# A change to a kernel

A Trainium2 kernel in raw Bass. Each change is traced through the code before it is run; then its result is given, and at the end why.

## The inputs

From the reference program:

~~~python
kernel_name = 'mk_xattn_ffn_d2_seqx_r4_72fc23'
~~~

The reference program's inputs, by name, type and shape:

~~~text
x: float32 [4, 512, 256]
ctx_1024: float32 [4, 512, 256]
L0_xattn_Wq: float32 [256, 256]
L0_xattn_bq: float32 [256]
L0_xattn_Wk: float32 [256, 256]
L0_xattn_bk: float32 [256]
L0_xattn_Wv: float32 [256, 256]
L0_xattn_bv: float32 [256]
L0_xattn_Wo: float32 [256, 256]
L0_xattn_bo: float32 [256]
L0_ffn_W_up: float32 [1024, 256]
L0_ffn_W_down: float32 [256, 1024]
L0_ffn_W_q: float32 [512, 256]
L0_ffn_keys: float32 [4, 64, 2, 64]
L0_ffn_down_embed: float32 [1024, 256]
L0_ffn_up_embed: float32 [1024, 256]
L1_xattn_Wq: float32 [256, 256]
L1_xattn_Wk: float32 [256, 256]
L1_xattn_Wv: float32 [256, 256]
L1_ffn_ln_gamma: float32 [256]
L1_ffn_ln_beta: float32 [256]
L1_ffn_gate_w: float32 [8, 256]
L1_ffn_w1: float32 [8, 512, 256]
L1_ffn_w2: float32 [8, 256, 512]
~~~

## The kernel

This version passes the check below. Parts that the changes do not touch are left out, as marked.

~~~python
from contextlib import ExitStack
import numpy as np
import concourse.bass as bass
from concourse import mybir
ALU = mybir.AluOpType
ACT = mybir.ActivationFunctionType
AX = mybir.AxisListType.X
F32 = mybir.dt.float32
F32R = mybir.dt.float32r
F16 = mybir.dt.float16
U32 = mybir.dt.uint32
P = 128
B, T, D = 4, 512, 256
TT, KC = T // P, D // P
H, DH = 16, 16
HG = 4
NG = H // HG
NU = NG * TT
SCALE = DH ** -0.5
SLOTS = 3
SROWS, MROW = 96, 96
BROW = 3 * DH
BIAS = 0.1
LEAD = 6
FF = 1024
FC = FF // P
NE = 1024
EC = NE // P
RH, NK, RD, TOPK = 4, 64, 64, 8
NX = NE // NK
TROWS = 96
R_LOGIT, R_THR = NK + NX, NK + NX + 1
DELTA = 2.0 ** -22
ME, MF = 8, 512
MC = MF // P
EPS = 1e-5
def shape_constants():
# ... lines 38 to 49 left out
    sel = np.zeros((TROWS, EC, 2, P), np.float32)
# ... lines 51 to 53 left out
        sel[R_LOGIT, c, 0, i] = 1
        sel[R_THR, c, 1, i] = 1
    return {
        "c_ident": np.eye(P, dtype=np.float32),
        "c_neg": -np.float32(BIAS) * np.eye(P, dtype=np.float32),
        "c_dist": np.abs(i[:, None] - i[None, :]).astype(np.float32),
        "c_kb": kb, "c_qb": qb,
        "c_sel": sel.reshape(TROWS, -1),
    }
class Own:
    def __init__(self, eng, sem, n, b):
        self.eng, self.sem, self.n, self.b, self.k = eng, sem, n, b, 0
    def __call__(self, ins):
        ins.then_inc(self.sem, 1)
        self.k += 1
    def wait(self, alone=False):
        self.eng.wait_ge(self.sem, self.b * self.n + self.k)
        if alone:
            self.eng.nop(nofuse=True)
    def close(self):
        assert self.k == self.n, (self.k, self.n)
def build(nc, a, out):
    ctx = ExitStack()
    with ctx:
        sb = lambda name, shape, dt=F32: ctx.enter_context(nc.sbuf_tensor(name, shape, dt))
        sem = lambda name: ctx.enter_context(nc.semaphore(name))
        wq = [sb(f"wq{l}", [P, KC, D]) for l in range(2)]
        wk = [sb(f"wk{l}", [P, KC, D]) for l in range(2)]
# ... lines 82 to 84 left out
        wdown_e = sb("wdown_e", [P, KC, NE])
# ... lines 86 to 91 left out
        bqk = sb("bqk", [P, 2, KC])
# ... lines 93 to 95 left out
        ident = sb("ident", [P, P])
# ... lines 97 to 99 left out
        sel = sb("sel", [TROWS, EC, 2, P], F32R)
        kb_c = sb("kb_c", [16, T], F32R)
# ... lines 102 to 106 left out
        xnT = sb("xnT", [P, KC, T])
        ctxT = sb("ctxT", [P, KC, T])
        v_aug = sb("v_aug", [P, TT, H, 32])
        split = sb("split", [P, 4, KC * T], F32R)
        pt = sb("pt", [P, 8, T])
        moe_w = sb("moe_w", [P, 2, 2 * MC * D])
        oT = sb("oT", [P, T])
        stack_q = [sb(f"stack_q{s}", [MROW + 1, HG, T], F32R) for s in range(SLOTS)]
        stack_k = [sb(f"stack_k{s}", [MROW + 1, HG, T], F32R) for s in range(SLOTS)]
        negmax = sb("negmax", [P, 2, HG * TT])
        m_sb = sb("m_sb", [HG * TT, 2, P], F32R)
        rec = sb("rec", [P, TT, HG])
# ... lines 119 to 133 left out
        hdc = sb("hdc", [P, TT])
        wc = sb("wc", [P, TT])
# ... lines 136 to 142 left out
        simcat = moe_w[:, 0, :].rearrange("p (t h c) -> p t h c", t=TT, h=RH)
        s64 = moe_w[:, 1, 0:1024].rearrange("p (a c) -> p a c", c=64)
        e64 = moe_w[:, 1, 1024:2048].rearrange("p (a c) -> p a c", c=64)
        tr = split[0:TROWS, :, :].rearrange("p s (h t) -> p (s h) t", h=2)
        pexp = [pt[:, i, :] for i in range(3)]
        pv_b = [pt[:, 3 + i, :] for i in range(3)]
        pth = [pt[:, 6 + i, :] for i in range(2)]
        qf, kf = pt[:, 0:2, :], pt[:, 2:4, :]
# ... lines 151 to 154 left out
        w2b = [moe_w[:, s, 1024:2048].rearrange("p (k f) -> p k f", k=MC) for s in range(2)]
        st_sel = pt[0:TROWS, 0:4, :].rearrange("p a b -> p (a b)")
# ... lines 157 to 161 left out
        ps = ctx.enter_context(nc.psum_tensor("ps", [P, 8, 512], F32))
        s_w = sem("weights_in"); s_ci = sem("consts_in")
        s_conv = sem("consts_ready"); s_ms = sem("memsets_done"); s_wret_ps = sem("wret_psum")
# ... lines 165 to 170 left out
        s_qk = sem("qk_psum"); s_qkf = sem("qk_float")
        s_split = sem("qk_split")
        s_v = sem("v_psum"); s_va = sem("v_ready")
        s_stk = [sem(f"stack_in{s}") for s in range(SLOTS)]
        slot_turn = lambda n: (len(range(n % SLOTS, 2 * NG, SLOTS)), n // SLOTS)
        s_s = sem("scores_psum"); s_red = sem("max_reduced")
# ... lines 177 to 189 left out
        s_c64 = sem("pairs_masked"); s_wc = sem("clamped_weight")
        s_row = sem("sim_rows_ready"); s_tt = sem("sim_turned")
        s_th = sem("sim_hi"); s_tl = sem("sim_lo")
        s_hd = sem("hd_psum"); s_hdc = sem("hd_copied")
        s_l = sem("logit_psum"); s_m = sem("mask_psum")
        s_pe = sem("p_exp"); s_pm = sem("p_masked")
        s_u = sem("u_ready"); s_t = sem("tanh_ready"); s_g = sem("gated")
        s_acc = sem("expert_weights"); s_yu = sem("y_up")
        s_gp = sem("gate_logits_psum"); s_gm = sem("gate_shifted"); s_ge = sem("gate_exp")
        s_mw = [sem(f"moe_weights_in{i}") for i in range(2)]
        s_mu = sem("moe_up_psum"); s_mg = sem("moe_gelu")
        s_md = sem("moe_down_psum"); s_ma = sem("moe_added")
        s_o = sem("out_stored")
        s_own = sem("dve_own"); s_owni = sem("dve_own_init")
        NW = 25
        NCI = 6
        STK = 16 * (6 * HG + 1)
        block = ctx.enter_context(nc.Block())
        @block.sync
        def _(sp):
            for dst, src in (
                (st_kb, a["c_kb"]), (st_qb, a["c_qb"]), (st_neg, a["c_neg"]), (st_dist, a["c_dist"]),
                (ident[:], a["c_ident"]), (st_sel, a["c_sel"]),
            ):
                sp.dma_start(dst, src).then_inc(s_ci, 16)
            kcut = lambda w: w.rearrange("(k p) n -> p k n", p=P)
            row = lambda v: v.rearrange("(a n) -> a n", a=1).broadcast_to([P, D])
# ... lines 217 to 227 left out
            ):
                sp.dma_start(dst, src).then_inc(s_w, 16)
                n += 1
            sp.wait_ge(s_conv, 4)
            for s in range(SLOTS):
                sp.dma_start(stack_k[s][BROW:BROW + 16, :, :].bitcast(F32),
                             kb_c[:, :].bitcast(F32).unsqueeze(1).broadcast_to([16, HG, T])).then_inc(s_kbin, 16)
            assert n == 21
            with sp.Fori(0, B) as b:
                def wait(s, value):
                    sp.wait_ge(s, value)
                    sp.nop(nofuse=True)
                if True:
                    sp.dma_start(x_in[:], a["x"][b].rearrange("(t p) d -> p t d", p=P)).then_inc(s_x, 16)
                    sp.dma_start(ctx_in[:], a["ctx"][b].rearrange("(t p) d -> p t d", p=P)).then_inc(s_ctx, 16)
                def load_stack(L, g):
                    n = NG * L + g
                    s = n % SLOTS
                    if g == 0:
                        wait(s_split, b * 4 + 2 * L + 2)
                    if n >= SLOTS:
                        wait(s_st, b * 64 + 8 * (n - SLOTS) + 8)
                    for j in range(HG):
                        h = HG * g + j
                        r, m = DH * (h % 8), h // 8
                        part = lambda i: split[r:r + DH, i, m * T:(m + 1) * T].bitcast(F32)
                        for r0, dst, i in ((0, stack_q, 0), (DH, stack_q, 1), (2 * DH, stack_q, 0),
                                           (0, stack_k, 2), (DH, stack_k, 2), (2 * DH, stack_k, 3)):
                            sp.dma_start(dst[s][r0:r0 + DH, j, :].bitcast(F32), part(i)).then_inc(s_stk[s], 16)
                    sp.dma_start(stack_q[s][BROW:BROW + 16, :, :].bitcast(F32),
                                 qb_c[:, L, :].bitcast(F32).unsqueeze(1).broadcast_to([16, HG, T])).then_inc(s_stk[s], 16)
                def load_max(L, g):
                    n = NG * L + g
                    wait(s_mc, b * 8 + n + 1)
                    sp.dma_start(stack_q[n % SLOTS][MROW:MROW + 1, :, :].bitcast(F32),
                                 m_sb[:, n % 2, :].bitcast(F32)).then_inc(s_mr[n % 2], 16)
# ... lines 264 to 267 left out
                for e in range(ME):
                    s = e % 2
                    if e >= 2:
                        wait(s_md, b * 32 + 4 * (e - 2) + 4)
                    sp.dma_start(w1b[s], a["w1"][e].rearrange("(k p) f -> p k f", p=P)).then_inc(s_mw[s], 16)
                    sp.dma_start(w2b[s], a["w2"][e].rearrange("(k p) f -> p k f", p=P)).then_inc(s_mw[s], 16)
                wait(s_yu, b * 8 + 8)
        @block.gpsimd
        def _(pool):
            fills = [(ones[:], 1.0), (v_aug[:], 0.0), (v_aug[:, :, :, DH:DH + 1], 1.0)]
            for s in range(SLOTS):
                fills += [(stack_q[s][64:96, :, :].bitcast(F32), 0.0), (stack_k[s][64:96, :, :].bitcast(F32), 0.0),
                          (stack_k[s][MROW:MROW + 1, :, :].bitcast(F32), 1.0)]
            for i, (dst, value) in enumerate(fills):
                if i:
                    pool.wait_ge(s_ms, i)
                pool.memset(dst, value).then_inc(s_ms, 1)
            pool.wait_ge(s_ms, 12)
            with pool.Fori(0, B) as b:
                pool.wait_ge(s_w, 16 * 21)
                pool.wait_ge(s_ln, b * 4 + 1)
                pool.tensor_tensor(x_in[:], x_in[:], bo_bc[:].unsqueeze(1).broadcast_to([P, TT, D]), ALU.add).then_inc(s_xb, 1)
                for q in range(EC * RH):
                    c = q // RH
                    pool.wait_ge(s_pm, b * 32 + q + 1)
                    if q % RH == 0:
                        pool.wait_ge(s_hdc, b * 8 + c + 1)
                    if q >= 3:
                        pool.wait_ge(s_g, b * 32 + q - 2)
                    pool.tensor_tensor(pv_b[q % 3], pexp[q % 3], hdT[:, c % 2, :], ALU.mult).then_inc(s_u, 1)
                pool.wait_ge(s_ma, b * 32 + 32)
                pool.dma_start(out[b].rearrange("(t p) d -> p t d", p=P), x_tok[:]).then_inc(s_o, 16)
                pool.wait_ge(s_o, b * 16 + 16)
        @block.scalar
        def _(act):
            with act.Fori(0, B) as b:
                def sqrt(i):
                    act.wait_ge(s_lnv, b * 5 + i + 1)
                    act.activation(sd[:], ve[:], ACT.Sqrt).then_inc(s_lnd, 1)
                def turned(i, dst, bank):
                    act.wait_ge(s_tr, b * 6 + i + 1)
                    act.copy(dst, ps[:, bank, :]).then_inc(s_tra, 1)
                def project(L):
                    for i in range(4):
                        which, m = divmod(i, 2)
                        act.wait_ge(s_qk, b * 8 + 4 * L + i + 1)
                        dst = (qf, kf)[which][:, m, :]
                        scale = (SCALE, 1.0)[which]
                        if L == 0:
                            act.activation(dst, ps[:, i, :], ACT.Identity, bias=bqk[:, which, m:m + 1], scale=scale).then_inc(s_qkf, 1)
                        else:
                            act.activation(dst, ps[:, i, :], ACT.Relu, scale=scale).then_inc(s_qkf, 1)
                    if L == 1:
                        for t in range(TT):
                            act.wait_ge(s_v, b * 8 + 4 + t + 1)
                            act.activation(v_aug[:, t, :, 0:DH], ps[:, 4 + t, 0:D].rearrange("p (h c) -> p h c", c=DH),
                                           ACT.Relu).then_inc(s_va, 1)
                def attend(L):
                    for u in range(-LEAD, NU + 1):
                        v = u + LEAD
                        if 0 <= u < NU:
                            if u >= 2:
                                act.wait_ge(s_pv, b * 32 + NU * L + u - 1)
                            for half in range(2):
                                act.wait_ge(s_st, b * 64 + 2 * (NU * L + u) + half + 1)
                                act.activation(pt[:, 4 * (u % 2) + 2 * half:4 * (u % 2) + 2 * half + 2, :],
                                               ps[:, 2 + 2 * half:4 + 2 * half, :], ACT.Exp).then_inc(s_e, 1)
                        if v > 0 and v % 4 == 0 and v <= NU:
                            n = NG * L + v // 4 - 1
                            act.wait_ge(s_mt, b * 8 + n + 1)
                            if n >= 2:
                                act.wait_ge(s_mr[n % 2], b * 64 + 16 * (n // 2))
                            act.copy(m_sb[:, n % 2, :], ps[0:HG * TT, 7, 0:P]).then_inc(s_mc, 1)
                        if u > 0 and u % 4 == 0:
                            n = NG * L + u // 4 - 1
                            act.wait_ge(s_pv, b * 32 + 4 * n + 4)
                            if n >= 1:
                                act.wait_ge(s_ot, b * 8 + n)
                            act.copy(oT[:], ps[:, 6, :]).then_inc(s_oT, 1)
                sqrt(0)
                turned(0, ctxT[:, 0, :], 2)
                turned(1, xnT[:, 0, :], 0)
                if True:
                    act.wait_ge(s_conv, 5)
                project(0)
                attend(0)
                turned(2, xnT[:, 0, :], 0)
                sqrt(1)
# ... lines 356 to 370 left out
                act.wait_ge(s_a64, b + 1)
                act.activation(e64, e64, ACT.Exp).then_inc(s_x64, 1)
                for h in range(RH):
                    act.wait_ge(s_tt, b * 4 + h + 1)
                    act.copy(tr[:, 2 * h, :], ps[0:TROWS, 2 + h, :]).then_inc(s_th, 1)
                act.wait_ge(s_c64, b + 1)
                for t in range(TT):
                    cols = e64[:, RH * t:RH * (t + 1), :]
                    act.activation(cols, cols, ACT.Silu, scale=hdc[:, t:t + 1], accum_out=wc[:, t:t + 1]).then_inc(s_wc, 1)
                for q in range(EC * RH + 2):
                    c, h = divmod(q, RH)
                    if q < EC * RH:
                        if h == 0:
                            act.wait_ge(s_hd, b * 8 + c + 1)
                            if c >= 2:
                                act.wait_ge(s_u, b * 32 + RH * (c - 1))
                            act.activation(hdT[:, c % 2, :], ps[:, c % 2, :], ACT.Copy, scale=0.5).then_inc(s_hdc, 1)
                        act.wait_ge(s_l, b * 32 + q + 1)
                        if q >= 3:
                            act.wait_ge(s_u, b * 32 + q - 2)
                        act.activation(pexp[q % 3], ps[:, 2 + q % 2, :], ACT.Exp).then_inc(s_pe, 1)
                    if q >= 2:
                        act.wait_ge(s_u, b * 32 + q - 1)
                        if q >= 4:
                            act.wait_ge(s_g, b * 32 + q - 3)
                        act.activation(pth[q % 2], pv_b[(q - 2) % 3], ACT.Tanh).then_inc(s_t, 1)
                sqrt(2)
                turned(4, xnT[:, 0, :], 0)
                project(1)
                attend(1)
                sqrt(3)
                turned(5, xnT[:, 0, :], 0)
# ... lines 403 to 412 left out
        def _(pe):
            def turn(bank, src, rows=P):
                for k in range(KC):
                    for t in range(TT):
                        ins = pe.transpose(ps[:, bank + k, t * P:(t + 1) * P], src[:, t, k * P:(k + 1) * P], ident[:])
                return ins
# ... lines 419 to 431 left out
                for k in range(KC):
                    ins = pe.matmul(ps[:, 2 + i, 0:ME], ones[:], src[:, k, :], start=(k == 0), stop=(k == KC - 1))
            ins.then_inc(s_wret_ps, 1)
            pe.wait_ge(s_ms, 12)
            pe.wait_ge(s_kbin, 16 * SLOTS)
            pe.wait_ge(s_conv, 5)
            pe.wait_ge(s_wret, 1)
            with pe.Fori(0, B) as b:
                def turned(i):
                    pe.wait_ge(s_tra, b * 6 + i + 1)
                    pe.wait_ge(s_trd, b * 6 + i + 1)
                def project(L):
                    for i in range(4):
                        which, m = divmod(i, 2)
                        w, src = ((wq, wk)[which][L], (xnT, ctxT)[which])
                        for k in range(KC):
                            ins = pe.matmul(ps[:, i, :], w[:, k, m * P:(m + 1) * P], src[:, k, :], start=(k == 0), stop=(k == KC - 1))
                        ins.then_inc(s_qk, 1)
                    for t in range(TT):
                        for k in range(KC):
                            ins = pe.matmul(ps[:, 4 + t, 0:D], ctxT[:, k, t * P:(t + 1) * P], wv[L][:, k, :], start=(k == 0), stop=(k == KC - 1))
                        ins.then_inc(s_v, 1)
                    pe.wait_ge(s_va, b * 8 + 4 * L + 4)
                def attend(L):
                    for u in range(-LEAD, NU + 2):
                        v = u + LEAD
                        if 0 <= u < NU:
                            g, c = divmod(u, TT)
                            n = NG * L + g
                            s = n % SLOTS
                            if c == 0:
                                pe.wait_ge(s_mr[n % 2], b * 64 + 16 * (n // 2 + 1))
                            for half in range(2):
                                if u:
                                    pe.wait_ge(s_e, b * 64 + 2 * (NU * L + u - 1) + half + 1)
                                for j in (2 * half, 2 * half + 1):
                                    ins = pe.matmul(ps[:, 2 + j, :], stack_k[s][0:MROW + 1, j, c * P:(c + 1) * P],
                                                    stack_q[s][0:MROW + 1, j, :], start=True, stop=(L == 1))
                                    if L == 0:
                                        for i in range(2):
                                            ins = pe.matmul(ps[:, 2 + j, c * P:(c + 1) * P], neg16[:, i, :], dist16[:], start=False, stop=(i == 1))
                                ins.then_inc(s_st, 1)
                        if 0 <= v < NU:
                            g, j = divmod(v, HG)
                            n = NG * L + g
                            s = n % SLOTS
                            if j == 0:
                                per, before = slot_turn(n)
                                pe.wait_ge(s_stk[s], b * (per * STK) + (before + 1) * STK)
                            for t in range(TT):
                                r = 64 * L + 4 * v + t
                                if 4 * v + t >= 2:
                                    pe.wait_ge(s_red, b * 128 + r - 1)
                                pe.matmul(ps[:, t % 2, :], stack_q[s][0:SROWS, j, t * P:(t + 1) * P],
                                          stack_k[s][0:SROWS, j, :], start=True, stop=True).then_inc(s_s, 1)
                        if 1 <= u <= NU:
                            g, c = divmod(u - 1, TT)
                            n = NG * L + g
                            pe.wait_ge(s_e, b * 64 + 2 * (NU * L + u - 1) + 2)
                            if c == 0 and n:
                                pe.wait_ge(s_oT, b * 8 + n)
                            for j in range(HG):
                                ins = pe.matmul(ps[32 * j:32 * j + 32, 6, :], v_aug[:, c, HG * g + j, :],
                                                pt[:, 4 * ((u - 1) % 2) + j, :], start=(c == 0), stop=(c == TT - 1))
                            ins.then_inc(s_pv, 1)
                        if v > 0 and v % 4 == 0 and v <= NU:
                            n = NG * L + v // 4 - 1
                            pe.wait_ge(s_red, b * 128 + 16 * (n + 1))
                            if n - NG * L >= 2:
                                pe.wait_ge(s_on, b * 8 + n - 1)
                            pe.transpose(ps[0:HG * TT, 7, 0:P], negmax[:, n % 2, :], ident[:]).then_inc(s_mt, 1)
                        if u >= 5 and u % 4 == 1:
                            n = NG * L + (u - 5) // 4
                            pe.wait_ge(s_oT, b * 8 + n + 1)
                            if n >= 1:
                                pe.wait_ge(s_on, b * 8 + n)
                            pe.wait_ge(s_mc, b * 8 + min(NG * L + NG, n + 2))
                            for t in range(TT):
                                ins = pe.transpose(ps[:, 7, t * P:(t + 1) * P], oT[:, t * P:(t + 1) * P], ident[:])
                            ins.then_inc(s_ot, 1)
                pe.wait_ge(s_ctx, b * 16 + 16)
                turn(2, ctx_in).then_inc(s_tr, 1)
                pe.wait_ge(s_ln, b * 4 + 1)
                turn(0, xn).then_inc(s_tr, 1)
                turned(0)
                turned(1)
                project(0)
                attend(0)
                pe.wait_ge(s_on, b * 8 + 4)
                turn(0, xn).then_inc(s_tr, 1)
# ... lines 522 to 537 left out
                def add_y(lhs, rhs, first):
                    for t in range(TT):
                        ins = pe.matmul(ps[:, 6 + t // 2, (t % 2) * D:(t % 2 + 1) * D], lhs[:, t * P:(t + 1) * P], rhs,
                                        start=(first and t % 2 == 0), stop=True, skip_group_check=True)
                    return ins
# ... lines 543 to 558 left out
                    ins.then_inc(s_tt, 1)
                pe.wait_ge(s_th, b * 4 + 4)
                pe.wait_ge(s_tl, b * 4 + 4)
                for c in range(EC + 1):
                    if c < EC:
                        if c >= 2:
                            pe.wait_ge(s_hdc, b * 8 + c - 1)
                        for k in range(KC):
                            ins = pe.matmul(ps[:, c % 2, :], wdown_e[:, k, c * P:(c + 1) * P], xnT[:, k, :], start=(k == 0), stop=(k == KC - 1))
                        ins.then_inc(s_hd, 1)
                        for h in range(RH):
                            q = RH * c + h
                            if q >= 2:
                                pe.wait_ge(s_pe, b * 32 + q - 1)
                            for i in range(2):
                                ins = pe.matmul(ps[:, 2 + q % 2, :], sel[:, c, 0, :], tr[:, 2 * h + i, :], start=(i == 0), stop=(i == 1))
                            ins.then_inc(s_l, 1)
                            if q >= 2:
                                pe.wait_ge(s_pm, b * 32 + q - 1)
                            for i in range(2):
                                ins = pe.matmul(ps[:, 4 + q % 2, :], sel[:, c, 1, :], tr[:, 2 * h + i, :], start=(i == 0), stop=(i == 1))
                            ins.then_inc(s_m, 1)
                    if c >= 1:
                        pe.wait_ge(s_acc, b * 8 + c)
                        add_y(acc[:, (c - 1) % 2, :], wup_e[:, c - 1, :], False).then_inc(s_yu, 1)
                pe.wait_ge(s_ln, b * 4 + 3)
                turn(0, xn).then_inc(s_tr, 1)
                turned(4)
                project(1)
                attend(1)
                pe.wait_ge(s_ln, b * 4 + 4)
                turn(0, xn).then_inc(s_tr, 1)
# ... lines 591 to 595 left out
                ins.then_inc(s_gp, 1)
                for e in range(ME + 1):
                    if e < ME:
                        pe.wait_ge(s_mw[e % 2], b * 128 + 32 * (e // 2 + 1))
                        for f in range(MC):
                            if e:
                                pe.wait_ge(s_mg, b * 32 + MC * (e - 1) + f + 1)
                            for k in range(KC):
                                ins = pe.matmul(ps[:, f, :], w1b[e % 2][:, k, f * P:(f + 1) * P], xnT[:, k, :], start=(k == 0), stop=(k == KC - 1))
                            ins.then_inc(s_mu, 1)
                    if e >= 1:
                        pe.wait_ge(s_mg, b * 32 + MC * e)
                        for t in range(TT):
                            if e >= 2:
                                pe.wait_ge(s_ma, b * 32 + 4 * (e - 2) + t + 1)
                            elif t == 3:
# ... lines 612 to 617 left out
        def _(dve):
# ... lines 619 to 648 left out
            with dve.Fori(0, B) as b:
# ... lines 650 to 661 left out
                def layernorm(i, src):
                    stats(i, src)
                    for t in range(TT):
                        ins = dve.tensor_scalar(xn[:, t, :], src[:, t, :], mv[:, t, 0:1], rstd[:, t:t + 1], ALU.subtract, ALU.mult)
                        if t < TT - 1:
                            own(ins)
                    own.wait()
                    ins.then_inc(s_ln, 1)
                def turned(i, dst, bank):
                    dve.wait_ge(s_tr, b * 6 + i + 1)
                    dve.tensor_copy(dst, ps[:, bank, :]).then_inc(s_trd, 1)
                def split_qk(L):
                    for which, src in enumerate((qf, kf)):
                        dve.wait_ge(s_qkf, b * 8 + 4 * L + 2 * which + 2)
                        flat = src.rearrange("p m t -> p (m t)")
                        own(dve.tensor_copy(split[:, 2 * which, :], flat))
                        own.wait()
                        dve.tensor_tensor(split[:, 2 * which + 1, :], flat, split[:, 2 * which, :].bitcast(F32), ALU.subtract).then_inc(s_split, 1)
                def attend(L):
                    for u in range(-LEAD, NU + 2):
                        v = u + LEAD
                        if 0 <= v < NU:
                            g, j = divmod(v, HG)
                            n = NG * L + g
                            if j == 0 and n >= 2:
                                dve.wait_ge(s_mt, b * 8 + n - 1)
                            for t in range(TT):
                                dve.wait_ge(s_s, b * 128 + 64 * L + 4 * v + t + 1)
                                dve.tensor_reduce(negmax[:, n % 2, 4 * j + t:4 * j + t + 1], ps[:, t % 2, :], AX, ALU.max, negate=True).then_inc(s_red, 1)
                        if u >= 5 and u % 4 == 1:
                            g = (u - 5) // 4
                            n = NG * L + g
                            dve.wait_ge(s_ot, b * 8 + n + 1)
                            o4 = ps[:, 7, :].rearrange("p (t j c) -> p t j c", t=TT, j=HG)
                            own(dve.reciprocal(rec[:], o4[:, :, :, DH]))
                            own.wait()
                            dst = xn[:, :, 64 * g:64 * (g + 1)].rearrange("p t (j c) -> p t j c", c=DH)
                            dve.tensor_tensor(dst, o4[:, :, :, 0:DH], rec[:].unsqueeze(3).broadcast_to([P, TT, HG, DH]), ALU.mult).then_inc(s_on, 1)
                            if L == 1:
                                dve.wait_ge(s_on, b * 8 + n + 1)
                                cols = slice(64 * g, 64 * (g + 1))
                                own(dve.tensor_tensor(x_tok[:, :, cols], x_tok[:, :, cols], xn[:, :, cols], ALU.add))
                dve.wait_ge(s_x, b * 16 + 16)
                layernorm(0, x_in)
                turned(0, ctxT[:, 1, :], 3)
                turned(1, xnT[:, 1, :], 1)
                split_qk(0)
                dve.wait_ge(s_ms, 12)
                for t in range(TT):
                    dve.wait_ge(s_v, b * 8 + t + 1)
                    dve.tensor_tensor(v_aug[:, t, :, 0:DH], ps[:, 4 + t, 0:D].rearrange("p (h c) -> p h c", c=DH),
                                      bv_bc[:].rearrange("p (h c) -> p h c", c=DH), ALU.add).then_inc(s_va, 1)
                attend(0)
                turned(2, xnT[:, 1, :], 1)
# ... lines 716 to 732 left out
                R = TT * RH
# ... lines 734 to 832 left out
                for e in range(ME):
                    for t in range(TT):
                        dve.wait_ge(s_md, b * 32 + 4 * e + t + 1)
                        if e:
                            dve.wait_ge(s_ma, b * 32 + 4 * (e - 1) + t + 1)
                        dve.scalar_tensor_tensor(out=x_tok[:, t, :], in0=ps[:, 4 + t, 0:D], scalar=comb[:, t, e:e + 1],
                                                 in1=x_tok[:, t, :], op0=ALU.mult, op1=ALU.add).then_inc(s_ma, 1)
                own.close()
OWN_STEPS = 182
def layout(i):
    c = np.ascontiguousarray
    f = lambda n: np.asarray(i[n])
    cols = lambda n: c(f(n).reshape(KC, P).T)
    return {
        "x": c(f("x")), "ctx": c(f("ctx_1024")),
        "wq0": c(f("L0_xattn_Wq").T), "wk0": c(f("L0_xattn_Wk").T), "wv0": c(f("L0_xattn_Wv").T), "wo0": c(f("L0_xattn_Wo").T),
        "bq": cols("L0_xattn_bq"), "bk": cols("L0_xattn_bk"), "bv": c(f("L0_xattn_bv")), "bo": c(f("L0_xattn_bo")),
        "w_ret": c(f("L0_ffn_W_q")), "keys": c(f("L0_ffn_keys").transpose(3, 0, 2, 1)),
        "down_e": c(f("L0_ffn_down_embed").T), "up_e": c(f("L0_ffn_up_embed")),
        "ff1": c(f("L0_ffn_W_up").T), "ff2": c(f("L0_ffn_W_down").T),
        "wq1": c(f("L1_xattn_Wq").T), "wk1": c(f("L1_xattn_Wk").T), "wv1": c(f("L1_xattn_Wv").T),
        "gate": c(f("L1_ffn_gate_w").T), "gamma": cols("L1_ffn_ln_gamma"), "beta": cols("L1_ffn_ln_beta"),
        "w1": c(f("L1_ffn_w1").transpose(0, 2, 1)), "w2": c(f("L1_ffn_w2").transpose(0, 2, 1)),
    }
def kernel(**inputs):
# ... lines 858 to 861 left out
    aps = {k: nc.dram_tensor("in_" + k, v.shape, mybir.dt.from_np(v.dtype), kind="ExternalInput").ap() for k, v in arrays.items()}
    out = nc.dram_tensor("out", (B, T, D), F32, kind="ExternalOutput").ap()
# ... lines 864 to 867 left out
~~~

## The check

Each version is built for the chip and then run in the instruction-level simulator with its race detector on. The run must end, and the outputs must be finite and agree with the reference within bounds. A version can fail by a data race, a semaphore race, a deadlock, NaN or inf, wrong values, a read of memory that it has not written, or a refusal by the build. The simulator fills memory that was never written with NaN and refuses most reads of bytes that still belong to an earlier tile. The race detector takes semaphore waits and drains, with what follows from them, as order. Queue order serves between TensorE's matmuls and transposes, except in the row-tile case below; on another engine it does not order a compute instruction's write after an earlier compute instruction's read, whatever the distance. It also counts as data races, when nothing orders them, two engines on one PSUM bank and 32-partition quadrant, reads included; two matmuls from different row tiles of one tiling mode into one bank and quadrant; and two Pool instructions in which different Q7 cores both read or both write the same 16 partitions, the cores being counted from each operand's start partition. A wait on an engine's compute instruction covers its earlier compute instructions. Most reads of SBUF or PSUM bytes last written under another tensor's name are refused, padding included.

## Change 1, to the kernel above

~~~diff
--- before.py
+++ after.py
@@ -18,8 +18,9 @@
 NU = NG * TT
 SCALE = DH ** -0.5
 SLOTS = 3
-SROWS, MROW = 96, 96
-BROW = 3 * DH
+PR = 2 * DH
+BROW = 3 * PR
+MROW = BROW + 16
 BIAS = 0.1
 LEAD = 6
 FF = 1024
@@ -58,6 +59,7 @@
         "c_neg": -np.float32(BIAS) * np.eye(P, dtype=np.float32),
         "c_dist": np.abs(i[:, None] - i[None, :]).astype(np.float32),
         "c_kb": kb, "c_qb": qb,
+        "c_par": np.stack([(i // DH) % 2 == 0, (i // DH) % 2 == 1], 1).astype(np.float32),
         "c_sel": sel.reshape(TROWS, -1),
     }
 class Own:
@@ -107,12 +109,14 @@
         xnT = sb("xnT", [P, KC, T])
         ctxT = sb("ctxT", [P, KC, T])
         v_aug = sb("v_aug", [P, TT, H, 32])
-        split = sb("split", [P, 4, KC * T], F32R)
+        par = sb("par", [P, 2])
+        qs = sb("qs", [P, 2, KC, 2, T], F32R)
+        ks = sb("ks", [P, 2, KC, T], F32R)
         pt = sb("pt", [P, 8, T])
         moe_w = sb("moe_w", [P, 2, 2 * MC * D])
         oT = sb("oT", [P, T])
         stack_q = [sb(f"stack_q{s}", [MROW + 1, HG, T], F32R) for s in range(SLOTS)]
-        stack_k = [sb(f"stack_k{s}", [MROW + 1, HG, T], F32R) for s in range(SLOTS)]
+        stack_k = [sb(f"stack_k{s}", [MROW + 1, HG // 2, T], F32R) for s in range(SLOTS)]
         negmax = sb("negmax", [P, 2, HG * TT])
         m_sb = sb("m_sb", [HG * TT, 2, P], F32R)
         rec = sb("rec", [P, TT, HG])
@@ -143,7 +147,7 @@
         simcat = moe_w[:, 0, :].rearrange("p (t h c) -> p t h c", t=TT, h=RH)
         s64 = moe_w[:, 1, 0:1024].rearrange("p (a c) -> p a c", c=64)
         e64 = moe_w[:, 1, 1024:2048].rearrange("p (a c) -> p a c", c=64)
-        tr = split[0:TROWS, :, :].rearrange("p s (h t) -> p (s h) t", h=2)
+        tr = qs[0:TROWS].rearrange("p i k h t -> p (i k h) t")
         pexp = [pt[:, i, :] for i in range(3)]
         pv_b = [pt[:, 3 + i, :] for i in range(3)]
         pth = [pt[:, 6 + i, :] for i in range(2)]
@@ -196,20 +200,21 @@
         s_u = sem("u_ready"); s_t = sem("tanh_ready"); s_g = sem("gated")
         s_acc = sem("expert_weights"); s_yu = sem("y_up")
         s_gp = sem("gate_logits_psum"); s_gm = sem("gate_shifted"); s_ge = sem("gate_exp")
-        s_mw = [sem(f"moe_weights_in{i}") for i in range(2)]
+        s_mw = [sem(f"moe_w1_in{i}") for i in range(2)]
+        s_mv = [sem(f"moe_w2_in{i}") for i in range(2)]
         s_mu = sem("moe_up_psum"); s_mg = sem("moe_gelu")
         s_md = sem("moe_down_psum"); s_ma = sem("moe_added")
         s_o = sem("out_stored")
         s_own = sem("dve_own"); s_owni = sem("dve_own_init")
         NW = 25
-        NCI = 6
-        STK = 16 * (6 * HG + 1)
+        NCI = 7
+        STK = 16 * 13
         block = ctx.enter_context(nc.Block())
         @block.sync
         def _(sp):
             for dst, src in (
                 (st_kb, a["c_kb"]), (st_qb, a["c_qb"]), (st_neg, a["c_neg"]), (st_dist, a["c_dist"]),
-                (ident[:], a["c_ident"]), (st_sel, a["c_sel"]),
+                (ident[:], a["c_ident"]), (st_sel, a["c_sel"]), (par[:], a["c_par"]),
             ):
                 sp.dma_start(dst, src).then_inc(s_ci, 16)
             kcut = lambda w: w.rearrange("(k p) n -> p k n", p=P)
@@ -229,9 +234,10 @@
                 sp.dma_start(dst, src).then_inc(s_w, 16)
                 n += 1
             sp.wait_ge(s_conv, 4)
+            sp.wait_ge(s_ms, 3 + SLOTS)
             for s in range(SLOTS):
                 sp.dma_start(stack_k[s][BROW:BROW + 16, :, :].bitcast(F32),
-                             kb_c[:, :].bitcast(F32).unsqueeze(1).broadcast_to([16, HG, T])).then_inc(s_kbin, 16)
+                             kb_c[:, :].bitcast(F32).unsqueeze(1).broadcast_to([16, HG // 2, T])).then_inc(s_kbin, 16)
             assert n == 21
             with sp.Fori(0, B) as b:
                 def wait(s, value):
@@ -243,17 +249,16 @@
                 def load_stack(L, g):
                     n = NG * L + g
                     s = n % SLOTS
-                    if g == 0:
-                        wait(s_split, b * 4 + 2 * L + 2)
+                    if g % 2 == 0:
+                        wait(s_split, b * 4 + 2 * L + g // 2 + 1)
                     if n >= SLOTS:
                         wait(s_st, b * 64 + 8 * (n - SLOTS) + 8)
-                    for j in range(HG):
-                        h = HG * g + j
-                        r, m = DH * (h % 8), h // 8
-                        part = lambda i: split[r:r + DH, i, m * T:(m + 1) * T].bitcast(F32)
-                        for r0, dst, i in ((0, stack_q, 0), (DH, stack_q, 1), (2 * DH, stack_q, 0),
-                                           (0, stack_k, 2), (DH, stack_k, 2), (2 * DH, stack_k, 3)):
-                            sp.dma_start(dst[s][r0:r0 + DH, j, :].bitcast(F32), part(i)).then_inc(s_stk[s], 16)
+                    for pair in range(HG // 2):
+                        r, m = PR * (2 * (g % 2) + pair), g // 2
+                        for blk, qi, ki in ((0, 0, 0), (1, 1, 0), (2, 0, 1)):
+                            rows = slice(PR * blk, PR * (blk + 1))
+                            sp.dma_start(stack_q[s][rows, 2 * pair:2 * pair + 2, :].bitcast(F32), qs[r:r + PR, qi, m, :, :].bitcast(F32)).then_inc(s_stk[s], 16)
+                            sp.dma_start(stack_k[s][rows, pair, :].bitcast(F32), ks[r:r + PR, ki, m, :].bitcast(F32)).then_inc(s_stk[s], 16)
                     sp.dma_start(stack_q[s][BROW:BROW + 16, :, :].bitcast(F32),
                                  qb_c[:, L, :].bitcast(F32).unsqueeze(1).broadcast_to([16, HG, T])).then_inc(s_stk[s], 16)
                 def load_max(L, g):
@@ -268,21 +273,22 @@
                 for e in range(ME):
                     s = e % 2
                     if e >= 2:
-                        wait(s_md, b * 32 + 4 * (e - 2) + 4)
+                        wait(s_mu, b * 32 + MC * (e - 2) + MC)
                     sp.dma_start(w1b[s], a["w1"][e].rearrange("(k p) f -> p k f", p=P)).then_inc(s_mw[s], 16)
-                    sp.dma_start(w2b[s], a["w2"][e].rearrange("(k p) f -> p k f", p=P)).then_inc(s_mw[s], 16)
+                    if e >= 2:
+                        wait(s_md, b * 32 + TT * (e - 2) + TT)
+                    sp.dma_start(w2b[s], a["w2"][e].rearrange("(k p) f -> p k f", p=P)).then_inc(s_mv[s], 16)
                 wait(s_yu, b * 8 + 8)
         @block.gpsimd
         def _(pool):
             fills = [(ones[:], 1.0), (v_aug[:], 0.0), (v_aug[:, :, :, DH:DH + 1], 1.0)]
             for s in range(SLOTS):
-                fills += [(stack_q[s][64:96, :, :].bitcast(F32), 0.0), (stack_k[s][64:96, :, :].bitcast(F32), 0.0),
-                          (stack_k[s][MROW:MROW + 1, :, :].bitcast(F32), 1.0)]
+                fills += [(stack_k[s][96:MROW + 1, :, :].bitcast(F32), 1.0)]
             for i, (dst, value) in enumerate(fills):
                 if i:
                     pool.wait_ge(s_ms, i)
                 pool.memset(dst, value).then_inc(s_ms, 1)
-            pool.wait_ge(s_ms, 12)
+            pool.wait_ge(s_ms, 3 + SLOTS)
             with pool.Fori(0, B) as b:
                 pool.wait_ge(s_w, 16 * 21)
                 pool.wait_ge(s_ln, b * 4 + 1)
@@ -307,21 +313,15 @@
                 def turned(i, dst, bank):
                     act.wait_ge(s_tr, b * 6 + i + 1)
                     act.copy(dst, ps[:, bank, :]).then_inc(s_tra, 1)
-                def project(L):
-                    for i in range(4):
-                        which, m = divmod(i, 2)
-                        act.wait_ge(s_qk, b * 8 + 4 * L + i + 1)
+                def to_float(L, which):
+                    for m in range(KC):
+                        act.wait_ge(s_qk, b * 8 + 4 * L + 2 * (1 - which) + m + 1)
                         dst = (qf, kf)[which][:, m, :]
                         scale = (SCALE, 1.0)[which]
                         if L == 0:
-                            act.activation(dst, ps[:, i, :], ACT.Identity, bias=bqk[:, which, m:m + 1], scale=scale).then_inc(s_qkf, 1)
+                            act.activation(dst, ps[:, 2 * which + m, :], ACT.Identity, bias=bqk[:, which, m:m + 1], scale=scale).then_inc(s_qkf, 1)
                         else:
-                            act.activation(dst, ps[:, i, :], ACT.Relu, scale=scale).then_inc(s_qkf, 1)
-                    if L == 1:
-                        for t in range(TT):
-                            act.wait_ge(s_v, b * 8 + 4 + t + 1)
-                            act.activation(v_aug[:, t, :, 0:DH], ps[:, 4 + t, 0:D].rearrange("p (h c) -> p h c", c=DH),
-                                           ACT.Relu).then_inc(s_va, 1)
+                            act.activation(dst, ps[:, 2 * which + m, :], ACT.Relu, scale=scale).then_inc(s_qkf, 1)
                 def attend(L):
                     for u in range(-LEAD, NU + 1):
                         v = u + LEAD
@@ -344,12 +344,12 @@
                             if n >= 1:
                                 act.wait_ge(s_ot, b * 8 + n)
                             act.copy(oT[:], ps[:, 6, :]).then_inc(s_oT, 1)
+                turned(0, ctxT[:, 0, :], 2)
                 sqrt(0)
-                turned(0, ctxT[:, 0, :], 2)
+                act.wait_ge(s_conv, 5)
+                to_float(0, 1)
                 turned(1, xnT[:, 0, :], 0)
-                if True:
-                    act.wait_ge(s_conv, 5)
-                project(0)
+                to_float(0, 0)
                 attend(0)
                 turned(2, xnT[:, 0, :], 0)
                 sqrt(1)
@@ -373,10 +373,6 @@
                 for h in range(RH):
                     act.wait_ge(s_tt, b * 4 + h + 1)
                     act.copy(tr[:, 2 * h, :], ps[0:TROWS, 2 + h, :]).then_inc(s_th, 1)
-                act.wait_ge(s_c64, b + 1)
-                for t in range(TT):
-                    cols = e64[:, RH * t:RH * (t + 1), :]
-                    act.activation(cols, cols, ACT.Silu, scale=hdc[:, t:t + 1], accum_out=wc[:, t:t + 1]).then_inc(s_wc, 1)
                 for q in range(EC * RH + 2):
                     c, h = divmod(q, RH)
                     if q < EC * RH:
@@ -394,9 +390,18 @@
                         if q >= 4:
                             act.wait_ge(s_g, b * 32 + q - 3)
                         act.activation(pth[q % 2], pv_b[(q - 2) % 3], ACT.Tanh).then_inc(s_t, 1)
+                act.wait_ge(s_c64, b + 1)
+                for t in range(TT):
+                    cols = e64[:, RH * t:RH * (t + 1), :]
+                    act.activation(cols, cols, ACT.Silu, scale=hdc[:, t:t + 1], accum_out=wc[:, t:t + 1]).then_inc(s_wc, 1)
                 sqrt(2)
+                to_float(1, 1)
                 turned(4, xnT[:, 0, :], 0)
-                project(1)
+                to_float(1, 0)
+                for t in range(TT):
+                    act.wait_ge(s_v, b * 8 + 4 + t + 1)
+                    act.activation(v_aug[:, t, :, 0:DH], ps[:, 4 + t, 0:D].rearrange("p (h c) -> p h c", c=DH),
+                                   ACT.Relu).then_inc(s_va, 1)
                 attend(1)
                 sqrt(3)
                 turned(5, xnT[:, 0, :], 0)
@@ -432,7 +437,7 @@
                 for k in range(KC):
                     ins = pe.matmul(ps[:, 2 + i, 0:ME], ones[:], src[:, k, :], start=(k == 0), stop=(k == KC - 1))
             ins.then_inc(s_wret_ps, 1)
-            pe.wait_ge(s_ms, 12)
+            pe.wait_ge(s_ms, 3 + SLOTS)
             pe.wait_ge(s_kbin, 16 * SLOTS)
             pe.wait_ge(s_conv, 5)
             pe.wait_ge(s_wret, 1)
@@ -440,18 +445,17 @@
                 def turned(i):
                     pe.wait_ge(s_tra, b * 6 + i + 1)
                     pe.wait_ge(s_trd, b * 6 + i + 1)
-                def project(L):
-                    for i in range(4):
-                        which, m = divmod(i, 2)
-                        w, src = ((wq, wk)[which][L], (xnT, ctxT)[which])
+                def project(L, which):
+                    w, src = (wq, wk)[which][L], (xnT, ctxT)[which]
+                    for m in range(KC):
                         for k in range(KC):
-                            ins = pe.matmul(ps[:, i, :], w[:, k, m * P:(m + 1) * P], src[:, k, :], start=(k == 0), stop=(k == KC - 1))
+                            ins = pe.matmul(ps[:, 2 * which + m, :], w[:, k, m * P:(m + 1) * P], src[:, k, :], start=(k == 0), stop=(k == KC - 1))
                         ins.then_inc(s_qk, 1)
+                def project_v(L):
                     for t in range(TT):
                         for k in range(KC):
                             ins = pe.matmul(ps[:, 4 + t, 0:D], ctxT[:, k, t * P:(t + 1) * P], wv[L][:, k, :], start=(k == 0), stop=(k == KC - 1))
                         ins.then_inc(s_v, 1)
-                    pe.wait_ge(s_va, b * 8 + 4 * L + 4)
                 def attend(L):
                     for u in range(-LEAD, NU + 2):
                         v = u + LEAD
@@ -459,13 +463,15 @@
                             g, c = divmod(u, TT)
                             n = NG * L + g
                             s = n % SLOTS
+                            if u == 0:
+                                pe.wait_ge(s_va, b * 8 + 4 * L + 4)
                             if c == 0:
                                 pe.wait_ge(s_mr[n % 2], b * 64 + 16 * (n // 2 + 1))
                             for half in range(2):
                                 if u:
                                     pe.wait_ge(s_e, b * 64 + 2 * (NU * L + u - 1) + half + 1)
                                 for j in (2 * half, 2 * half + 1):
-                                    ins = pe.matmul(ps[:, 2 + j, :], stack_k[s][0:MROW + 1, j, c * P:(c + 1) * P],
+                                    ins = pe.matmul(ps[:, 2 + j, :], stack_k[s][0:MROW + 1, j // 2, c * P:(c + 1) * P],
                                                     stack_q[s][0:MROW + 1, j, :], start=True, stop=(L == 1))
                                     if L == 0:
                                         for i in range(2):
@@ -482,8 +488,8 @@
                                 r = 64 * L + 4 * v + t
                                 if 4 * v + t >= 2:
                                     pe.wait_ge(s_red, b * 128 + r - 1)
-                                pe.matmul(ps[:, t % 2, :], stack_q[s][0:SROWS, j, t * P:(t + 1) * P],
-                                          stack_k[s][0:SROWS, j, :], start=True, stop=True).then_inc(s_s, 1)
+                                pe.matmul(ps[:, t % 2, :], stack_q[s][0:MROW, j, t * P:(t + 1) * P],
+                                          stack_k[s][0:MROW, j // 2, :], start=True, stop=True).then_inc(s_s, 1)
                         if 1 <= u <= NU:
                             g, c = divmod(u - 1, TT)
                             n = NG * L + g
@@ -497,6 +503,8 @@
                         if v > 0 and v % 4 == 0 and v <= NU:
                             n = NG * L + v // 4 - 1
                             pe.wait_ge(s_red, b * 128 + 16 * (n + 1))
+                            if n == NG * L:
+                                pe.wait_ge(s_va, b * 8 + 4 * L + 4)
                             if n - NG * L >= 2:
                                 pe.wait_ge(s_on, b * 8 + n - 1)
                             pe.transpose(ps[0:HG * TT, 7, 0:P], negmax[:, n % 2, :], ident[:]).then_inc(s_mt, 1)
@@ -511,11 +519,13 @@
                             ins.then_inc(s_ot, 1)
                 pe.wait_ge(s_ctx, b * 16 + 16)
                 turn(2, ctx_in).then_inc(s_tr, 1)
+                turned(0)
+                project(0, 1)
                 pe.wait_ge(s_ln, b * 4 + 1)
                 turn(0, xn).then_inc(s_tr, 1)
-                turned(0)
+                project_v(0)
                 turned(1)
-                project(0)
+                project(0, 0)
                 attend(0)
                 pe.wait_ge(s_on, b * 8 + 4)
                 turn(0, xn).then_inc(s_tr, 1)
@@ -559,32 +569,33 @@
                     ins.then_inc(s_tt, 1)
                 pe.wait_ge(s_th, b * 4 + 4)
                 pe.wait_ge(s_tl, b * 4 + 4)
-                for c in range(EC + 1):
-                    if c < EC:
-                        if c >= 2:
-                            pe.wait_ge(s_hdc, b * 8 + c - 1)
-                        for k in range(KC):
-                            ins = pe.matmul(ps[:, c % 2, :], wdown_e[:, k, c * P:(c + 1) * P], xnT[:, k, :], start=(k == 0), stop=(k == KC - 1))
-                        ins.then_inc(s_hd, 1)
-                        for h in range(RH):
-                            q = RH * c + h
+                def expert_products(c):
+                    if c >= 2:
+                        pe.wait_ge(s_hdc, b * 8 + c - 1)
+                    for k in range(KC):
+                        ins = pe.matmul(ps[:, c % 2, :], wdown_e[:, k, c * P:(c + 1) * P], xnT[:, k, :], start=(k == 0), stop=(k == KC - 1))
+                    ins.then_inc(s_hd, 1)
+                expert_products(0)
+                for q in range(RH * EC + 1):
+                    c, h = divmod(q, RH)
+                    if q < RH * EC:
+                        if h == 0 and c + 1 < EC:
+                            expert_products(c + 1)
+                        for i0, base, done, mine in ((0, 2, s_pe, s_l), (1, 4, s_pm, s_m)):
                             if q >= 2:
-                                pe.wait_ge(s_pe, b * 32 + q - 1)
+                                pe.wait_ge(done, b * 32 + q - 1)
                             for i in range(2):
-                                ins = pe.matmul(ps[:, 2 + q % 2, :], sel[:, c, 0, :], tr[:, 2 * h + i, :], start=(i == 0), stop=(i == 1))
-                            ins.then_inc(s_l, 1)
-                            if q >= 2:
-                                pe.wait_ge(s_pm, b * 32 + q - 1)
-                            for i in range(2):
-                                ins = pe.matmul(ps[:, 4 + q % 2, :], sel[:, c, 1, :], tr[:, 2 * h + i, :], start=(i == 0), stop=(i == 1))
-                            ins.then_inc(s_m, 1)
-                    if c >= 1:
+                                ins = pe.matmul(ps[:, base + q % 2, :], sel[:, c, i0, :], tr[:, 2 * h + i, :], start=(i == 0), stop=(i == 1))
+                            ins.then_inc(mine, 1)
+                    if (h == 1 and c >= 1) or q == RH * EC:
                         pe.wait_ge(s_acc, b * 8 + c)
                         add_y(acc[:, (c - 1) % 2, :], wup_e[:, c - 1, :], False).then_inc(s_yu, 1)
+                project(1, 1)
                 pe.wait_ge(s_ln, b * 4 + 3)
                 turn(0, xn).then_inc(s_tr, 1)
+                project_v(1)
                 turned(4)
-                project(1)
+                project(1, 0)
                 attend(1)
                 pe.wait_ge(s_ln, b * 4 + 4)
                 turn(0, xn).then_inc(s_tr, 1)
@@ -596,7 +607,7 @@
                 ins.then_inc(s_gp, 1)
                 for e in range(ME + 1):
                     if e < ME:
-                        pe.wait_ge(s_mw[e % 2], b * 128 + 32 * (e // 2 + 1))
+                        pe.wait_ge(s_mw[e % 2], b * 64 + 16 * (e // 2 + 1))
                         for f in range(MC):
                             if e:
                                 pe.wait_ge(s_mg, b * 32 + MC * (e - 1) + f + 1)
@@ -605,6 +616,7 @@
                             ins.then_inc(s_mu, 1)
                     if e >= 1:
                         pe.wait_ge(s_mg, b * 32 + MC * e)
+                        pe.wait_ge(s_mv[(e - 1) % 2], b * 64 + 16 * ((e - 1) // 2 + 1))
                         for t in range(TT):
                             if e >= 2:
                                 pe.wait_ge(s_ma, b * 32 + 4 * (e - 2) + t + 1)
@@ -671,12 +683,20 @@
                     dve.wait_ge(s_tr, b * 6 + i + 1)
                     dve.tensor_copy(dst, ps[:, bank, :]).then_inc(s_trd, 1)
                 def split_qk(L):
-                    for which, src in enumerate((qf, kf)):
-                        dve.wait_ge(s_qkf, b * 8 + 4 * L + 2 * which + 2)
-                        flat = src.rearrange("p m t -> p (m t)")
-                        own(dve.tensor_copy(split[:, 2 * which, :], flat))
+                    dve.wait_ge(s_qkf, b * 8 + 4 * L + 2)
+                    for m in range(KC):
+                        own(dve.tensor_copy(ks[:, 0, m, :], kf[:, m, :]))
                         own.wait()
-                        dve.tensor_tensor(split[:, 2 * which + 1, :], flat, split[:, 2 * which, :].bitcast(F32), ALU.subtract).then_inc(s_split, 1)
+                        own(dve.tensor_tensor(ks[:, 1, m, :], kf[:, m, :], ks[:, 0, m, :].bitcast(F32), ALU.subtract))
+                    for m in range(KC):
+                        dve.wait_ge(s_qkf, b * 8 + 4 * L + 2 + m + 1)
+                        for h in range(2):
+                            own(dve.tensor_scalar(qs[:, 0, m, h, :], qf[:, m, :], par[:, h:h + 1], None, ALU.mult))
+                        own.wait()
+                        for h in range(2):
+                            ins = dve.scalar_tensor_tensor(out=qs[:, 1, m, h, :], in0=qf[:, m, :], scalar=par[:, h:h + 1],
+                                                           in1=qs[:, 0, m, h, :].bitcast(F32), op0=ALU.mult, op1=ALU.subtract)
+                        ins.then_inc(s_split, 1)
                 def attend(L):
                     for u in range(-LEAD, NU + 2):
                         v = u + LEAD
@@ -702,11 +722,11 @@
                                 cols = slice(64 * g, 64 * (g + 1))
                                 own(dve.tensor_tensor(x_tok[:, :, cols], x_tok[:, :, cols], xn[:, :, cols], ALU.add))
                 dve.wait_ge(s_x, b * 16 + 16)
+                turned(0, ctxT[:, 1, :], 3)
                 layernorm(0, x_in)
-                turned(0, ctxT[:, 1, :], 3)
                 turned(1, xnT[:, 1, :], 1)
                 split_qk(0)
-                dve.wait_ge(s_ms, 12)
+                dve.wait_ge(s_ms, 3 + SLOTS)
                 for t in range(TT):
                     dve.wait_ge(s_v, b * 8 + t + 1)
                     dve.tensor_tensor(v_aug[:, t, :, 0:DH], ps[:, 4 + t, 0:D].rearrange("p (h c) -> p h c", c=DH),
@@ -838,7 +858,7 @@
                         dve.scalar_tensor_tensor(out=x_tok[:, t, :], in0=ps[:, 4 + t, 0:D], scalar=comb[:, t, e:e + 1],
                                                  in1=x_tok[:, t, :], op0=ALU.mult, op1=ALU.add).then_inc(s_ma, 1)
                 own.close()
-OWN_STEPS = 182
+OWN_STEPS = 194
 def layout(i):
     c = np.ascontiguousarray
     f = lambda n: np.asarray(i[n])
~~~

### Trace

1. The diff in order, without judgement.
 - Constants: PR=32, BROW=96, MROW=112; SROWS is gone. New `c_par` [128,2].
 - SBUF: `split` is replaced by `par`, `qs` [P,2,2,2,512] and `ks` [P,2,2,512]; `stack_k` is halved; `tr` becomes a view of `qs`.
 - Semaphores: `s_mv` is split off `s_mw`; NCI=7; STK=16*13.
 - sync: `par` load, a wait on `s_ms`, kb broadcast over 2, `load_stack` by pairs with `s_split` at even g, MoE loads split in two.
 - gpsimd: fewer fills, `s_ms` total 6.
 - ACT: `project` becomes `to_float(L, which)`, K before Q; `turned(0)` goes ahead of `sqrt(0)`; the Silu block goes after the expert loop.
 - PE: `project(L, which)`, `project_v`; the `s_va` wait moves into `attend`; expert loop reordered; K=112 and 113 rows.
 - DVE: new `split_qk`; `turned(0)` before `layernorm`; OWN_STEPS 194.

2. Space and counts. `split` was 16 KiB per partition. `qs` is 2*2*2*512*4 = 16 KiB, `ks` is 8 KiB, and `stack_k` gives back 3*4 = 12 KiB, so the total falls. STK: 2 pairs * 3 blocks * 2 DMAs + 1 = 13. Own steps: the old `split_qk` had 2 per layer; the new has 4 for `ks` and 4 for `qs`, so 8 per layer. 182 + 2*6 = 194. The fills are 3 + 3 = 6, equal to `3 + SLOTS`.

3. Head mapping. For g=3, pair=1: r = 32*(2*1+1) = 96, m=1; heads 14 and 15 lie at features 224 to 255, which is m=1, rows 96 to 127. `par[:, h:h+1]` keeps one half of the 32 rows, so the shared 32-row K gives one head's product. Blocks (0,0), (1,0), (0,1) are hi·hi, lo·hi, hi·lo. The values are right.

4. Are all rows 0 to 112 written? In `stack_q`, rows 0–95 come from `qs`, 96–111 from `qb_c`, 112 from `load_max`; the score product for the max reads only 0–111. In `stack_k`, rows 96–112 are set to 1.0, then 96–111 are overwritten after `sp.wait_ge(s_ms, 3 + SLOTS)`; PE waits for `s_kbin`. The memset starts at partition 96 and covers 17 rows. No row stays unwritten.

5. `par`: it is loaded under `s_ci`. The wait that uses NCI is in an omitted line, so it is not judged.

6. Start of a batch, layer 0. PE: `turn(2, ctx_in)`, `turned(0)`, `project(0, 1)` into banks 2,3 with `s_qk` 1,2, wait `s_ln` 1, `turn(0, xn)`, `project_v(0)`, `turned(1)`, `project(0, 0)` into banks 0,1 with `s_qk` 3,4. ACT waits `4*L + 2*(1 - which) + m + 1`: 1,2 for K and 3,4 for Q, which matches. DVE does `turned(0)`, then `layernorm(0)`, which needs ACT's `sqrt(0)` after its own `turned(0)`. There is no cycle. `turned(0)` orders the copies out of banks 2,3 before `project(0, 1)` writes them.

7. Does `to_float(1, 1)` overwrite pt[2:4], which are pexp[2] and pv_b[0], too early? It follows `sqrt(2)` and `s_qk` 5, and PE's `project(1, 1)` follows `pe.wait_ge(s_acc, b * 8 + c)` with c=8. The eighth accumulation lies behind all gating, hence behind `s_u`, `s_pm` and `s_pe`. The same wait frees banks 2,3.

8. Expert loop on PE. `expert_products(c+1)` is issued at h=0; at c=1 it computes product 2 and waits `s_hdc` 1, which ACT gives at q=0. At q=5 PE waits `s_acc` 1, which needs q up to 3, all issued. At q=32 it waits `s_acc` 8. No cycle shows. The moved Silu block still waits `s_c64`; its consumers of `s_wc` are in omitted lines.

9. The MoE loads. Expert 2's w1 waits `s_mu` 4 and its w2 waits `s_md` 4. PE waits `s_mw` at b*64+16 per turn and `s_mv` likewise; four loads per slot per batch make 64. This closes.

10. The moved `s_va` wait. It formerly closed `project`, before any part of `attend`. Banks 4,5 are next written at u=0, where `if u == 0: pe.wait_ge(s_va, ...)` stands, and bank 7 at v=4, where the wait for `n == NG * L` stands. Bank 6 comes after u=0. Banks 4–7 are covered.

11. Are banks 0,1 covered? ACT's `to_float(L, 0)` reads bank 0 (m=0) and bank 1 (m=1), raising `s_qkf` to 4L+3 and 4L+4. The first writes in `attend` are at u=-6, v=0: t=0 writes `ps[:, 0, :]`, t=1 writes `ps[:, 1, :]`. The line `if 4*v + t >= 2` skips the `s_red` wait for both. What remains is `pe.wait_ge(s_stk[s], ...)` at j=0.

12. What does that wait cover? The `s_stk` increments come from the DMAs of `load_stack(L, 0)`, issued after `wait(s_split, b * 4 + 2 * L + g // 2 + 1)`, which is 2L+1. DVE raises `s_split` to 2L+1 at the end of m=0, having waited `s_qkf` at 4L+2+0+1 = 4L+3. That is ACT's read of bank 0 only. The read of bank 1 raises 4L+4, which DVE awaits in its m=1 trip, behind `s_split` 2L+2; sync asks for that only at g=2.

13. Is there another route? Before the change `s_split` 2L+2 stood for `s_qkf` 4L+4, and the `s_va` wait at the end of `project` also followed DVE's whole split (L=0) or ACT's Q reads (L=1). Now `turned(1)` and `turned(4)` cover only ACT work before `to_float(L, 0)`. The `s_va` wait comes at u=-2 at the earliest, and the `s_red` waits start at t=2. Sync's call order is in omitted lines, but the printed wait inside `load_stack(L, 0)` asks only 2L+1. Nothing printed orders ACT's read of bank 1 before PE's t=1 write of bank 1. The Trainium skill's PSUM page treats TensorE and ScalarE on one bank and quadrant as needing a semaphore, and the DMA's length is not a semaphore.

14. Does the same early release hurt `pt`? Exp at u=0 writes pt[0:4], where DVE may still read qf for m=1. The Exp needs `s_mr`, behind `s_red` 16, whose reduces follow the split on DVE's queue; a wait covers earlier instructions of that engine. `qs` for m=1 is read only from g=2, after 2L+2. These close.

15. Weighing: the values, counts and other banks hold. The one gap is bank 1 in both layers: ACT's `to_float(L, 0)` m=1 read against PE's first bank-1 score matmul, unordered by semaphores on every schedule though far apart in time. A detector that takes only waits as order should report it first in layer 0 of the first batch. The forecast is a data race.

Verdict before the run: it fails with a data race (chance of passing: 14 in 100).

### Result

The version failed with a data race.

~~~text
PsumBankConflict: PSUM bank conflict (core 0): PE WRITE(ps) and the earlier Activation READ(ps) both use PSUM bank 1, partitions 0-31, and nothing orders them: the earlier instruction is Activation instruction #7 and engine PE is only synchronized with Activation instructions through #6.
Prior Instruction I-605 : ACT Activation wait:S[qk_psum]>=R[Activation_tmp_602] out=[dt.float32@pt_set+512:[[4096, 128], [1, 512]]] in=[dt.float32@ps_set+512:[[4096, 128], [1, 512]], dt.float32@bqk_set+1:[[4, 128], [1, 1]], 0.25, 0] func=ActivationFunctionType.Identity  update:S[qk_float]++1
Current Instruction I-1498 :  PE Matmult out=[dt.float32@ps_set+512:[[4096, 128], [1, 512]]] in=[dt.float32r@stack_k0_set:[[1024, 112], [1, 512]], dt.float32r@stack_q0_set+128:[[2048, 112], [1, 128]]] start_tensor_calc=True stop_tensor_calc=True tile_size=(128, 128) tile_position=(0, 0)  update:S[scores_psum]++1
~~~

## Trying a fix

Steps 11 to 13 of the trace found this. The message's ACT I-605, reading `ps_set+512` with bias `bqk_set+1`, is `to_float(0, 0)` at m=1. PE I-1498 is the v=0, t=1 score matmul. PE knows ACT through #6, not #7; it needs `s_qkf` 4L+4.

~~~diff
--- before.py
+++ after.py
@@ -458,4 +458,5 @@
                         ins.then_inc(s_v, 1)
                 def attend(L):
+                    pe.wait_ge(s_qkf, b * 8 + 4 * L + 4)
                     for u in range(-LEAD, NU + 2):
                         v = u + LEAD
~~~

The wait stands before every bank 0 and 1 score matmul in both layers and covers all of ACT's Q reads. ACT needs only `s_qk` 4L+4, already issued by `project(L, 0)`, so no cycle arises. Later `s_qkf` increments follow PE's next projection, hence this wait. Early stack loads stay. The remaining risk is a later fault the first one hid, chiefly the moved Silu block, whose consumers and `moe_w` reload order rest partly on left-out lines. Chance of passing: 81 in 100.

The patched version deadlocked.

~~~text
DeadlockException: Deadlock detected!
simulate(): machine quiescent with 21 timeline(s) still parked — deadlock:
  Core 0: PE waits for DVE, DVE waits for PE.
  The program has branches, so an instruction said to be still to come may never run.
  Core 0: PE is stuck at I-2379 (Matmult, kernel.py:551): expert_weights (Sem167) is 0 and must be >= 1. DVE I-4164 (TensorTensor, kernel.py:808) would add 1, but comes 4 instructions after I-4156, where DVE is stuck; 7 more instructions would add to it.
  Core 0: DVE is stuck at I-4156 (EventSemaphore, just before kernel.py:792): mask_psum (Sem161) is 6 and must be >= 7. PE I-2336 (Matmult, kernel.py:589) adds 1 on each pass of its loop, and PE is stuck in that loop at I-2379; 31 more instructions would add to it.
[cut]
~~~

### A second try, on top of the first

The bank 1 fault is gone; a deadlock it hid now shows. PE is stuck at I-2379 wanting `expert_weights` 1, which is `s_acc` before `add_y` at c=1, h=1, or q=5. By then PE has raised `s_m` for q=0 to 5, hence `mask_psum` 6. DVE is stuck at I-4156 wanting 7, the mask of q=6, and its first `s_acc` increment at I-4164 comes 4 instructions later. Step 8 took q up to 3 as enough; DVE runs ahead on masks before finishing a chunk. The line at fault is `(h == 1 and c >= 1)`. PE must issue q=6 first, so h=2 is the least. Left-out DVE lines could hold one more mask wait; h=3 gives 8 and matches the version before the change, where `add_y` for chunk c-1 followed all four heads of c. The rest is cut.

~~~diff
--- before.py
+++ after.py
@@ -589,5 +589,5 @@
                                 ins = pe.matmul(ps[:, base + q % 2, :], sel[:, c, i0, :], tr[:, 2 * h + i, :], start=(i == 0), stop=(i == 1))
                             ins.then_inc(mine, 1)
-                    if (h == 1 and c >= 1) or q == RH * EC:
+                    if (h == RH - 1 and c >= 1) or q == RH * EC:
                         pe.wait_ge(s_acc, b * 8 + c)
                         add_y(acc[:, (c - 1) % 2, :], wup_e[:, c - 1, :], False).then_inc(s_yu, 1)
~~~

At c=1 PE now raises `s_m` to 8 before asking for `s_acc` 1, and 4c+4 at each later chunk. `s_yu` still reaches 8, with the last at q=32. Expert products stay one chunk ahead, and their `s_hdc` waits are met by ACT. DVE had reached its mask loop, so no `s_wc` wait before it blocks the moved Silu block. Later conflicts over `e64`, `moe_w` or layer 1 remain possible. Chance of passing: 80 in 100.

The patched version passed the check.

The run confirms both hunks together for the simulator; the patched version was not run on a chip. The new `s_qkf` wait alone moved the first failure on to the deadlock. They cure both faults. The wait also holds the t=0 matmul, which needs only bank 0 free; just before t=1 would do. `h == RH - 1` gives up the earlier `add_y`. No run tried h=2: the extra mask wait feared there was a guess at left-out DVE lines.

## Why change 1 failed

Two rules decide, both from the stated check: two engines on one PSUM bank and quadrant, reads included, must be ordered, and the run must end.

In the kernel before the change, `load_stack` waited for `s_split` `2 * L + 2` at g=0, and `project` ended in an `s_va` wait that followed the Q reads. `add_y` for chunk c-1 came after all four heads of chunk c, so PE had handed DVE every mask of c before it waited.

The PSUM page says the hardware does not arbitrate a TensorE write against a ScalarE read of one bank and quadrant, so an overlap on a chip would raise a collision error and could give ACT wrong data. The DVE work and DMAs in between make overlap unlikely in time; not run.

The trace in hindsight. Steps 11 to 13 hold and decided the first failure, in layer 0 as step 15 expected. Step 8 is false where it says that `s_acc` 1 needs q up to 3: the second run shows DVE wanting the mask of q=6 first, so there was a cycle, and step 15's "one gap" was too few. Step 8 rested on left-out DVE lines without saying so, while steps 5, 8 for `s_wc`, and 13 named theirs. The patched version keeps the early `s_split` release, the moved `s_va` wait and the `qs`, `ks` and `s_mv` changes, which bears out steps 3, 4, 9, 10 and 14 for the simulator only. The same gap in layer 1 is closed by the same wait; it was not reached in the failing run.

To carry over. When a release is split per chunk or a wait is moved later, list each buffer and PSUM bank that the old wait covered and trace, for the first access to each that must be ordered after an earlier use, which of those uses its remaining waits reach. First trips that skip a steady-state wait, as under `if 4*v + t >= 2`, need some other order after any earlier use of the same bank or bytes that they must be ordered after. When a wait is moved earlier, count what the awaited engine must still receive first; if its lines are left out, its lag is unknown, and "no cycle" is not shown.
